# A change to a kernel

A Trainium2 kernel in raw Bass. Each change is traced through the code before it is run; then its result is given, and at the end why.

## The inputs

The reference program's inputs, by name, type and shape:

~~~text
x: float32 [32, 64, 256]
ctx_2048: float32 [32, 64, 256]
mask_BxS2_bf1: bool [32, 64]
L0_attn_wq: float32 [256, 256]
L0_attn_bq: float32 [256]
L0_attn_wk: float32 [256, 256]
L0_attn_bk: float32 [256]
L0_attn_wv: float32 [256, 256]
L0_attn_bv: float32 [256]
L0_attn_wo: float32 [256, 256]
L0_attn_bo: float32 [256]
L0_xattn_Wq: float32 [256, 256]
L0_xattn_Wk: float32 [256, 64]
L0_xattn_Wv: float32 [256, 64]
L0_xattn_Wo: float32 [256, 256]
L0_ffn_gate_w: float32 [8, 256]
L0_ffn_w_gate: float32 [8, 256, 176]
L0_ffn_w_up: float32 [8, 256, 176]
L0_ffn_w_down: float32 [8, 176, 256]
L0_ffn_shgate_w: float32 [256]
L0_ffn_shw_gate: float32 [256, 352]
L0_ffn_shw_up: float32 [256, 352]
L0_ffn_shw_down: float32 [352, 256]
~~~

## The kernel

This version passes the check below. Parts that the changes do not touch are left out, as marked.

~~~python
from contextlib import ExitStack
import numpy as np
import concourse.bass as bass
from concourse import mybir
F32 = mybir.dt.float32
U32 = mybir.dt.uint32
I32 = mybir.dt.int32
U8 = mybir.dt.uint8
BF16 = mybir.dt.bfloat16
F32R = mybir.dt.float32r
ALU = mybir.AluOpType
ACT = mybir.ActivationFunctionType
AX = mybir.AxisListType
P = 128
B, S, D = 32, 64, 256
TILES = B * S // P
KC = D // P
HEADS, DH = 16, 16
GROUPS = 4
SEQS = P // S
HALF = HEADS // 2
NE, H = 8, 176
# ... lines 23 to 33 stand in the diff
W_SHDOWN = W_SHUP + KC * HS
W_END = W_SHDOWN + 3 * D
FIRST_SPLIT = 2
W_PARTS = 12
W_PART = -(-W_END // (2 * W_PARTS)) * 2
W_ALL = W_PART * W_PARTS
STEADY = range(6, TILES - 2)
LN_EPS = 1e-5
DEN_EPS = 1e-8
BIG = float(np.finfo(np.float32).max)
def wait(eng, sem, count):
    if isinstance(count, int) and count <= 0:
        return
    eng.wait_ge(sem, count)
def has(t, ahead):
    return not isinstance(t, int) or 0 <= t + ahead < TILES
def splits(t):
    return not isinstance(t, int) or 0 <= t - FIRST_SPLIT < W_PARTS
def attention_iterations(eng, body, last, prepare):
# ... lines 53 to 60 left out
    for t in range(STEADY.stop, last):
# ... lines 62 to 66 left out
def build(nc, a, out):
    with ExitStack() as ctx:
        def sb(name, shape, dt=F32):
            return ctx.enter_context(nc.sbuf_tensor(name, shape, dt))
# ... lines 71 to 80 left out
        not_first = sb("not_first", [P, NE, TILES])
        iota_slot = sb("iota_slot", [1, SLOT_TILES])
        ones8 = sb("ones8", [P, NE])
        before = sb("before", [P, P])
        before_b = sb("before_b", [P, P], BF16)
        ones_b = sb("ones_b", [P, P], BF16)
        zeros = sb("zeros", [P, D + 1])
        w_hi = sb("w_hi", [P, W_ALL], F32R)
        w_lo = sb("w_lo", [P, W_ALL], F32R)
        x_all = sb("x_all", [P, TILES, D])
        st3 = sb("st3", [P, 6])
        mv3 = sb("mv3", [P, 2])
        neg_mean3 = sb("neg_mean3", [P, 1])
        ve3 = sb("ve3", [P, 1])
# ... lines 95 to 102 stand in the diff
        pe8 = sb("pe8", [P, TILES, NE])
        psum8 = sb("psum8", [P, TILES])
        prec8 = sb("prec8", [P, TILES])
        prob = sb("prob", [P, TILES, NE])
        prob2 = sb("prob2", [P, TILES, NE])
        is_top = sb("is_top", [P, TILES, NE])
        top = sb("top", [P, 2, TILES])
        top_e = sb("top_e", [P, TILES])
        tsum = sb("tsum", [P, TILES])
        trec = sb("trec", [P, TILES])
        w_choice = sb("w_choice", [P, 2, TILES])
        hot = sb("hot", [P, 2, TILES, NE])
        hot_b = sb("hot_b", [P, 2, TILES * NE], BF16)
        in_tile = sb("in_tile", [P, NE, TILES])
# ... lines 117 to 126 left out
        first = sb("first", [P, NE])
# ... lines 128 to 132 left out
        with ExitStack() as attention:
            def sb_attn(name, shape, dt=F32):
                return attention.enter_context(nc.sbuf_tensor(name, shape, dt))
# ... lines 136 to 163 left out
            kv_bd = sb_attn("kv_bd", [P, SEQS, 2, P + HALF])
            den = sb_attn("den", [P, 2, HALF])
            rden = sb_attn("rden", [P, 2, HALF])
            o = sb_attn("o", [P, D])
            oT = sb_attn("oT", [P, KC, P])
            ctx_sb = sb_attn("ctx_sb", [P, D])
            st2 = sb_attn("st2", [P, 6])
            mv2 = sb_attn("mv2", [P, 2])
            rs2 = sb_attn("rs2", [P, 1])
            xn2 = sb_attn("xn2", [P, D])
            xcT = sb_attn("xcT", [P, 2 * KC, P])
            q2T = sb_attn("q2T", [P, KC, P])
            k_bd = sb_attn("k_bd", [P, 2, 2, P])
            v_bd = sb_attn("v_bd", [P, 2, SEQS * GROUPS, 2, DH + 1])
            smax = sb_attn("smax", [P, HEADS])
# ... lines 179 to 184 stand in the diff
            sc = sb_attn("sc", [P, HEADS * S])
# ... lines 186 to 191 stand in the diff
        s_hh = sb("s_hh", [P, 2, 3, P], F32R)
        s_hl = sb("s_hl", [P, 2, 3, P], F32R)
        xs = sb("xs", [P, 4, D + 1])
        out_row = sb("out_row", [P, 4], U32)
        e_th = sb("e_th", [P, 2, H])
        e_gg = sb("e_gg", [P, 2, H])
        e_h = sb("e_h", [P, 2, H])
        e_hh = sb("e_hh", [HC, 2, 2, P], F32R)
        e_hl = sb("e_hl", [HC, 2, 2, P], F32R)
        e_y = sb("e_y", [P, 4, D])
        yg = sb("yg", [P, 4, 2, D])
        y1 = sb("y1", [P, 2, D])
        y2 = sb("y2", [P, 4, D])
        xs_d = nc.dram_tensor("xs_rows", (SLOT_TILES * P, D + 1), F32).ap()
        y_d = nc.dram_tensor("y_rows", (SPARE + 2 * B * S, D), F32).ap()
        ps = ctx.enter_context(nc.psum_tensor("ps", [P, 8, 512], F32))
        A0, A1, A2, A3, B0, B1, B2, B3 = range(8)
        TX, GT, UP, HT, DN, LG = 0, 1, 3, 5, 6, 7
        EX, EG, EH, ED = 0, 2, 4, 6
        names = """x_first x_rest w_self w_cross const_in ident_in heads_in mask_in ctx_in w_ffn consts_v consts_p early_exp
            ln1_st ln1_mv ln1_ve ln1_rs ln1_done xn1T_mm xn1T_ready kv_mm q_mm k1_ready ke_ready kf_ready
            v_ready q1_ready qe_ready qf_ready kvs_mm kvs_ready numden_mm den_ready rden_ready o_ready oT_mm oT_ready
            attn_mm xbo_ready x1_ready
            ln2_st ln2_mv ln2_ve ln2_rs ln2_done xcT_mm xcT_ready ckv_mm q2_mm kbd_ready vbd_ready q2T_ready
# ... lines 216 to 222 stand in the diff
            xs_in0 xs_in1 xs_in2 xs_in3
            e_xT_mm e_xh_ready e_xl_ready gu_mm e_th_ready e_gg_ready e_h_ready e_hT_mm e_hh_ready e_hl_ready
            e_down_mm e_y_ready ys_out0 ys_out1 ys_out2 ys_out3 out_rows_ready out_row_ready y_in0 y_in1 y_in2 y_in3 y1_ready y_ready
            stored0 stored1 stored2 stored3
            dve_passed pe_passed pool_passed"""
        sm = {n: sem(n) for n in names.split()}
        x_d = a["x"].rearrange("b s d -> (b s) d").rearrange("(t p) d -> p t d", p=P)
        ctx_d = a["ctx"].rearrange("b s d -> (b s) d")
# ... lines 231 to 237 stand in the diff
        @block.sync
        def _(sp):
            sp.dma_start(x_all[:, 0:2, :], x_d[:, 0:2, :]).then_inc(sm["x_first"], 16)
            sp.dma_start(ident[:, :], a["ident"]).then_inc(sm["ident_in"], 16)
            sp.dma_start(wkv[:, :, :], a["wkv"]).then_inc(sm["w_self"], 16)
            sp.dma_start(bkv[:, :], bcast(a["bkv"], 2 * D)).then_inc(sm["w_self"], 16)
            sp.dma_start(wq[:, :, :], a["wq"]).then_inc(sm["w_self"], 16)
            sp.dma_start(bq1[:, :], a["bq"]).then_inc(sm["w_self"], 16)
            sp.dma_start(own_head[:, :], a["own_head"]).then_inc(sm["heads_in"], 16)
            sp.dma_start(block_mask[:, :], a["block_mask"]).then_inc(sm["heads_in"], 16)
            sp.dma_start(x_all[:, 2:TILES, :], x_d[:, 2:TILES, :]).then_inc(sm["x_rest"], 16)
            sp.dma_start(wo[:, :, :], a["wo"]).then_inc(sm["w_cross"], 16)
            sp.dma_start(bo[:, :], bcast(a["bo"], D)).then_inc(sm["w_cross"], 16)
            sp.dma_start(ctx_sb[:, :], ctx_d[0:P, :]).then_inc(sm["ctx_in"], 16)
            sp.dma_start(xwk[:, :, :], a["xwk"]).then_inc(sm["w_cross"], 16)
            sp.dma_start(xwv[:, :, :], a["xwv"]).then_inc(sm["w_cross"], 16)
            sp.dma_start(xwq[:, :, :], a["xwq"]).then_inc(sm["w_cross"], 16)
            sp.dma_start(xwo[:, :, :], a["xwo"]).then_inc(sm["w_cross"], 16)
            sp.dma_start(row_head[:, :], a["row_head"]).then_inc(sm["mask_in"], 16)
            sp.dma_start(row_half[:, :], a["row_half"]).then_inc(sm["mask_in"], 16)
            sp.dma_start(alibi[:, :], a["alibi"]).then_inc(sm["mask_in"], 16)
# ... lines 259 to 264 stand in the diff
            sp.dma_start(not_first[:, :, :].rearrange("p e t -> p (e t)"), a["not_first"]).then_inc(sm["const_in"], 16)
            sp.dma_start(iota_slot[:, :], a["iota_slot"]).then_inc(sm["const_in"], 16)
            sp.dma_start(before[:, :], a["before"]).then_inc(sm["const_in"], 16)
            sp.wait_ge(sm["zeros_ready"], 1)
            sp.dma_start(xs_d.rearrange("(n p) d -> p n d", p=P),
                         spread(zeros[:, :].rearrange("p (o d) -> p o d", o=1), 1, SLOT_TILES)).then_inc(sm["zeroed"], 16)
            def next_ctx(t):
                sp.wait_ge(sm["xcT_mm"], t)
                sp.dma_start(ctx_sb[:, :], ctx_d[bass.ds(t * P, P), :]).then_inc(sm["ctx_in"], 16)
            def next_weights(c, half):
                wait(sp, sm["w_lo_ready"], c - 1)
                sp.dma_start(w_stage[:, half, :], a["w_ffn"][:, bass.ds(c * W_PART, W_PART)]).then_inc(sm[f"w_part{half}"], 16)
            next_ctx(1)
            next_weights(0, 0)
# ... lines 279 to 288 left out
            def load_slots(i, q):
                wait(sp, sm["e_xT_mm"], i - 3)
                wait(sp, sm["out_row_ready"], i - 3)
                sp.dma_start(xs[:, q, :], xs_d[bass.ds(i * P, P), :]).then_inc(sm[f"xs_in{q}"], 16)
# ... lines 293 to 300 left out
            def load_y(t, q):
                wait(sp, sm["y_ready"], t - 3)
                sp.dma_start(yg[:, q, :, :], y_d[bass.ds(t * 2 * P + SPARE, 2 * P), :].rearrange("(p r) d -> p r d", r=2)
# ... lines 304 to 315 left out
        def _(pool):
# ... lines 317 to 330 left out
            def rstd3(t):
                wait(pool, sm["ln3_rs"], t)
                rstd(mv3[:, 1:2], ve3[:, :], rs3[:, bass.ds(t, 1)], sm["ln3_mv"], sm["ln3_ve"], sm["ln3_rs"], t + 1)
                pool.wait_ge(sm["neg_mean_ready"], t + 1)
                pool.wait_ge(sm["ln3_rs"], t + 1)
                nc.gpsimd.tensor_tensor(nb3[:, bass.ds(t, 1)], neg_mean3[:, :], rs3[:, bass.ds(t, 1)], ALU.mult).then_inc(sm["ln3_nb"], 1)
            def add_bo(t):
                pool.wait_ge(sm["ln1_done"], t + 1)
                xt = x_all[:, bass.ds(t, 1), :].rearrange("p t d -> p (t d)")
                nc.gpsimd.tensor_tensor(xt, xt, bo[:, :], ALU.add).then_inc(sm["xbo_ready"], 1)
            def score_bias(t):
                wait(pool, sm["sc_ready"], t)
                ko = spread(key_off[:, bass.ds(t, 1), :], 1, HEADS)
# ... lines 344 to 346 left out
            def subtract_max(t):
                pool.wait_ge(sm["smax_ready"], t + 1)
                v = sc[:, :].rearrange("p (h k) -> p h k", h=HEADS)
                nc.gpsimd.tensor_tensor(v, v, spread(smax[:, :].rearrange("p (h o) -> p h o", o=1), 2, S),
                                        ALU.subtract).then_inc(sm["sub_ready"], 1)
            def split_low(c, half):
                pool.wait_ge(sm["w_hi_ready"], c + 1)
                cols = bass.ds(c * W_PART, W_PART)
                nc.gpsimd.tensor_tensor(w_lo[:, cols], w_stage[:, half, :], w_hi[:, cols].bitcast(F32),
                                        ALU.subtract).then_inc(sm["w_lo_ready"], 1)
# ... lines 357 to 371 left out
            nc.gpsimd.memset(zeros[:, :], 0.0).then_inc(sm["zeros_ready"], 1)
            rstd1(0)
            def prepare():
                pool.wait_ge(sm["w_cross"], 16 * W_CROSS)
                pool.wait_ge(sm["mask_in"], 16 * W_MASK)
                pool.wait_ge(sm["consts_v"], 8)
            attention_iterations(pool, body, TILES + 3, prepare)
            pool.wait_ge(sm["const_in"], 16 * W_CONST)
            pool.wait_ge(sm["zeroed"], 16)
            pool.wait_ge(sm["pos_ready"], 1)
            def send(t, p):
                wait(pool, sm[f"sent{p}"], 16 * (t - p))
                nc.gpsimd.tensor_copy(pos_now[:, p, :], pos[:, :, bass.ds(t, 1)].rearrange("p r t -> p (r t)")
                                      ).then_inc(sm["pos_now_ready"], 1)
                alone(pool, sm["pool_passed"])
                nc.gpsimd.tensor_copy(xn3[:, p, :, D:D + 1].rearrange("p r o -> p (r o)"),
                                      out_rows[:, bass.ds(t, 1), :].rearrange("p t r -> p (t r)")
# ... lines 389 to 393 left out
                for r in range(2):
                    nc.gpsimd.indirect_dma_start(
                        out=xs_d[:, :], out_offset=bass.IndirectOffsetOnAxis(ap=pos_now[:, p, r:r + 1], axis=0),
# ... lines 397 to 403 left out
            def scatter_out(i, q):
# ... lines 405 to 407 left out
                nc.gpsimd.indirect_dma_start(
                    out=y_d[:, :], out_offset=bass.IndirectOffsetOnAxis(ap=out_row[:, q:q + 1], axis=0),
# ... lines 410 to 417 left out
        def _(pe):
            T = nc.tensor
            def transpose_x(t):
                pe.wait_ge(sm["ln1_done"], t + 1)
                for k in range(KC):
                    mm = T.transpose(ps[:, A0, k * P:(k + 1) * P], xn1[:, k * P:(k + 1) * P], ident[:, :])
                mm.then_inc(sm["xn1T_mm"], 1)
            def project_kv(t):
                pe.wait_ge(sm["xn1T_ready"], t + 1)
                for k in range(KC):
                    mm = T.matmul(ps[:, A2, :], xn1T[:, k, :], wkv[:, k, :], start=(k == 0), stop=(k == KC - 1))
                mm.then_inc(sm["kv_mm"], 1)
            def project_q(t):
                for c in range(KC):
                    for k in range(KC):
                        mm = T.matmul(ps[:, A0, (KC + c) * P:(KC + c + 1) * P], wq[:, k, c * P:(c + 1) * P], xn1T[:, k, :],
                                      start=(k == 0), stop=(k == KC - 1))
                mm.then_inc(sm["q_mm"], 1)
            def key_value(t):
# ... lines 437 to 440 left out
                for s in range(SEQS):
                    rows = slice(s * S, (s + 1) * S)
                    for c in range(2):
                        for j in range(4):
                            g = c * 4 + j
                            mm = T.matmul(ps[32 * j:32 * j + 32, (A2, A1)[s], c * 33:c * 33 + 33],
                                          kf[rows, g * 32:g * 32 + 32], vo[rows, g, :], start=True, stop=True)
                mm.then_inc(sm["kvs_mm"], 1)
            def query_kv(t):
                pe.wait_ge(sm["kvs_ready"], t + 1)
                pe.wait_ge(sm["qf_ready"], t + 1)
                for c in range(2):
                    for s in range(SEQS):
                        mm = T.matmul(ps[s * S:(s + 1) * S, A1, c * (P + HALF):(c + 1) * (P + HALF)],
                                      qf[:, c, s * S:(s + 1) * S], kv_bd[:, s, c, :], start=True, stop=True)
                mm.then_inc(sm["numden_mm"], 1)
            def transpose_o(t):
                pe.wait_ge(sm["o_ready"], t + 1)
                for k in range(KC):
                    mm = T.transpose(ps[:, A1, k * P:(k + 1) * P], o[:, k * P:(k + 1) * P], ident[:, :])
                mm.then_inc(sm["oT_mm"], 1)
            def project_attn(t):
                pe.wait_ge(sm["oT_ready"], t + 1)
                for k in range(KC):
                    mm = T.matmul(ps[:, A1, 0:D], oT[:, k, :], wo[:, k, :], start=(k == 0), stop=(k == KC - 1))
                mm.then_inc(sm["attn_mm"], 1)
            def transpose_xc(t):
                pe.wait_ge(sm["ctx_in"], 16 * (t + 1))
                pe.wait_ge(sm["q1_ready"], 2 * (t + 2 if has(t, 1) else t + 1))
                for k in range(KC):
                    T.transpose(ps[:, A0, (KC + k) * P:(KC + k + 1) * P], ctx_sb[:, k * P:(k + 1) * P], ident[:, :])
                pe.wait_ge(sm["ln2_done"], t + 1)
                for k in range(KC):
                    mm = T.transpose(ps[:, A0, k * P:(k + 1) * P], xn2[:, k * P:(k + 1) * P], ident[:, :])
                mm.then_inc(sm["xcT_mm"], 1)
            def project_ctx(t):
                pe.wait_ge(sm["xcT_ready"], t + 1)
                wait(pe, sm["sc_ready"], t)
                for c in range(2):
                    for k in range(KC):
                        T.matmul(ps[:, B2, c * P:(c + 1) * P],
                                 xwk_rep[:, k, 2 * c:2 * c + 2, :, :].rearrange("p g h d -> p (g h d)"),
                                 xcT[:, KC + k, :], start=(k == 0), stop=(k == KC - 1))
                for s in range(SEQS):
                    for r in range(2):
                        for k in range(KC):
                            mm = T.matmul(ps[r * S:(r + 1) * S, B2, 256 + s * S:256 + (s + 1) * S],
                                          xcT[:, KC + k, s * S:(s + 1) * S], xwv[:, k, :],
# ... lines 489 to 495 stand in the diff
                                      start=(k == 0), stop=(k == KC - 1))
                mm.then_inc(sm["q2_mm"], 1)
            def scores(t, c):
                if c == 0:
                    pe.wait_ge(sm["q2T_ready"], t + 1)
                    pe.wait_ge(sm["kbd_ready"], t + 1)
                    pe.wait_ge(sm["vbd_ready"], t + 1)
                    wait(pe, sm["prT_ready"], 2 * t)
                    wait(pe, sm["logits_ready"], t - 2)
                    alone(pe, sm["pe_passed"])
                for j in range(4):
                    q = slice(32 * j, 32 * j + 32)
                    for s in range(SEQS):
                        mm = T.matmul(ps[s * S:(s + 1) * S, B0 + j, c * P:(c + 1) * P],
# ... lines 510 to 513 left out
            def transpose_probs(t):
                pe.wait_ge(sm["exp_ready"], t + 1)
                for b in range(8):
                    mm = T.transpose(ps[:, B0 + b // 4, (b % 4) * P:(b % 4 + 1) * P], pr[:, b * P:(b + 1) * P],
                                     ident[:, :])
                mm.then_inc(sm["prT_mm"], 1)
            def probs_values(t, q):
# ... lines 521 to 523 left out
                for c in range(2):
                    for j in range(4):
                        for s in range(SEQS):
                            col = (c * 4 + j) * 2 * (DH + 1)
                            mm = T.matmul(ps[s * S:(s + 1) * S, A3, col:col + 2 * (DH + 1)],
                                          prT[:, 2 * j + c, s * S:(s + 1) * S],
                                          v_bd[:, q, s * GROUPS + 2 * c + j // 2, :, :].rearrange("p h e -> p (h e)"),
                                          start=True, stop=True)
                mm.then_inc(sm["pv_mm"], 1)
            def transpose_o2(t):
                pe.wait_ge(sm["o2_ready"], t + 1)
                for k in range(KC):
                    mm = T.transpose(ps[:, A3, k * P:(k + 1) * P], o2[:, k * P:(k + 1) * P], ident[:, :])
                mm.then_inc(sm["o2T_mm"], 1)
            def project_cross(t):
                pe.wait_ge(sm["o2T_ready"], t + 1)
# ... lines 540 to 549 stand in the diff
                for k in range(KC):
# ... lines 551 to 561 stand in the diff
                    transpose_x3(t - 4)
                if has(t, -1):
                    project_ctx(t - 1)
                if has(t, 0):
                    query_kv(t)
                if has(t, 1):
                    transpose_x(t + 1)
                if has(t, -1):
                    project_q2(t - 1)
                if has(t, 0):
                    transpose_o(t)
                if has(t, 1):
                    project_kv(t + 1)
                if has(t, -4):
# ... lines 576 to 581 left out
                    project_q(t + 1)
                if has(t, -2):
                    probs_values(t - 2, q)
                if has(t, -1):
                    scores(t - 1, 0)
                if has(t, -2):
                    transpose_o2(t - 2)
                if has(t, -1):
                    scores(t - 1, 1)
                if has(t, 1):
                    key_value(t + 1)
                if has(t, 0):
                    transpose_xc(t)
                if has(t, -2):
# ... lines 596 to 605 stand in the diff
            def ranks():
                pe.wait_ge(sm["hotb_ready"], 1)
                for r in range(2):
                    T.matmul(ps[:, LG, 0:NE * TILES], before_b[:, :], hot_b[:, r, :], start=(r == 0), stop=(r == 1))
                for r in range(2):
                    mm = T.matmul(ps[:, LG, NE * TILES:2 * NE * TILES], ones_b[:, :], hot_b[:, r, :], start=(r == 0), stop=(r == 1))
                mm.then_inc(sm["rank_mm"], 1)
            def transpose_sx(t, p):
                pe.wait_ge(sm["s_x_ready"], t + 1)
                wait(pe, sm["s_xl_ready"], t)
                for k in range(KC):
                    mm = T.transpose(ps[:, TX, k * P:(k + 1) * P], xn3[:, p, 0, k * P:(k + 1) * P], ident[:, :])
                mm.then_inc(sm["s_xT_mm"], 1)
            def shared_gate_up(t, p):
                pe.wait_ge(sm["s_xl_ready"], t + 1)
                wait(pe, sm["s_h_ready"], t - 1)
                for bank, base, done in ((GT, W_SHGATE, "s_gate_mm"), (UP, W_SHUP, "s_up_mm")):
                    for k in range(KC):
                        mm = product(ps[:, bank + p, 0:HS], xh[:, p, k, :], xl[:, p, k, :], slice(0, P),
                                     slice(base + k * HS, base + (k + 1) * HS), k == 0, k == KC - 1)
                    mm.then_inc(sm[done], 1)
            def transpose_sh(t, p):
                pe.wait_ge(sm["s_h_ready"], t + 1)
                wait(pe, sm["s_hl_ready"], t)
                T.transpose(ps[:, HT, 0:P], s_h[:, p, 0:P], ident[:, :])
                T.transpose(ps[:, HT, P:2 * P], s_h[:, p, P:2 * P], ident[:, :])
                T.transpose(ps[0:HS_LAST, HT, 2 * P:3 * P], s_h[:, p, 2 * P:HS], ident[:, :]).then_inc(sm["hT_mm"], 1)
            def shared_down(t, p):
                pe.wait_ge(sm["s_hl_ready"], t + 1)
                wait(pe, sm["x3_ready"], t)
                for c in range(3):
                    rows = slice(0, P if c < 2 else HS_LAST)
                    mm = product(ps[:, DN, 0:D], s_hh[rows, p, c, :], s_hl[rows, p, c, :], rows,
                                 slice(W_SHDOWN + c * D, W_SHDOWN + (c + 1) * D), c == 0, c == 2)
# ... lines 640 to 663 left out
            def transpose_slots(i, q):
# ... lines 665 to 667 left out
                for k in range(KC):
                    mm = T.transpose(ps[:, EX + p, k * P:(k + 1) * P], xs[:, q, k * P:(k + 1) * P], ident[:, :])
                mm.then_inc(sm["e_xT_mm"], 1)
            def gate_up(i, p, e):
                pe.wait_ge(sm["e_xl_ready"], i + 1)
                wait(pe, sm["e_h_ready"], i - 1)
                for k in range(KC):
                    mm = product(ps[:, EG + p, 0:2 * H], xh[:, p, k, :], xl[:, p, k, :], slice(0, P),
                                 bass.ds(e * (KC * 2 * H) + (W_GU + k * 2 * H), 2 * H), k == 0, k == KC - 1)
                mm.then_inc(sm["gu_mm"], 1)
            def transpose_h(i, p):
                pe.wait_ge(sm["e_h_ready"], i + 1)
                wait(pe, sm["e_hl_ready"], i - 1)
                for c in range(2):
                    mm = T.transpose(ps[0:HC, EH + p, c * P:(c + 1) * P], e_h[:, p, c * HC:(c + 1) * HC], ident[:, :])
                mm.then_inc(sm["e_hT_mm"], 1)
            def expert_down(i, p, e):
                pe.wait_ge(sm["e_hl_ready"], i + 1)
                wait(pe, sm["e_y_ready"], i - 1)
                for c in range(2):
                    mm = product(ps[:, ED + p, 0:D], e_hh[:, p, c, :], e_hl[:, p, c, :], slice(0, HC),
                                 bass.ds(e * (2 * D) + (W_DOWN + c * D), D), c == 0, c == 1)
# ... lines 690 to 707 left out
        def _(act):
            A = nc.scalar
            def k_exp(t):
                act.wait_ge(sm["k1_ready"], t + 1)
                wait(act, sm["kf_ready"], t)
                A.activation(ke[:, :], k1[:, :], ACT.Exp, bias=minus_one[:, :]).then_inc(sm["ke_ready"], 1)
            def q_exp(t):
                act.wait_ge(sm["q_mm"], t + 1)
                wait(act, sm["qf_ready"], t)
                for c in range(KC):
                    A.activation(q1[:, c, :], ps[:, A0, (KC + c) * P:(KC + c + 1) * P], ACT.Identity,
                                 bias=bq1[:, c:c + 1]).then_inc(sm["q1_ready"], 1)
                act.wait_ge(sm["q1_ready"], 2 * (t + 1))
                A.activation(qe[:, :, :], q1[:, :, :], ACT.Exp, bias=minus_one[:, :]).then_inc(sm["qe_ready"], 1)
            def copy_xcT(t):
                act.wait_ge(sm["xcT_mm"], t + 1)
                wait(act, sm["q2_mm"], t)
                A.activation(xcT[:, :, :].rearrange("p c t -> p (c t)"), ps[:, A0, :], ACT.Copy).then_inc(sm["xcT_ready"], 1)
            def copy_prT(t):
                act.wait_ge(sm["prT_mm"], t + 1)
                wait(act, sm["pv_mm"], t)
                for b in range(2):
                    A.activation(prT[:, 4 * b:4 * b + 4, :].rearrange("p c t -> p (c t)"), ps[:, B0 + b, :],
                                 ACT.Copy).then_inc(sm["prT_ready"], 1)
            def scale_q2(t):
                act.wait_ge(sm["q2_mm"], t + 1)
                wait(act, sm["scores_mm"], t)
                A.activation(q2T[:, :, :].rearrange("p c t -> p (c t)"), ps[:, B3, 0:D], ACT.Copy,
                             scale=DH ** -0.5).then_inc(sm["q2T_ready"], 1)
            def copy_oT(t):
                act.wait_ge(sm["oT_mm"], t + 1)
                wait(act, sm["attn_mm"], t)
                A.activation(oT[:, :, :].rearrange("p c t -> p (c t)"), ps[:, A1, 0:D], ACT.Copy).then_inc(sm["oT_ready"], 1)
            def copy_o2T(t):
                act.wait_ge(sm["o2T_mm"], t + 1)
                wait(act, sm["xo_mm"], t)
                A.activation(o2T[:, :, :].rearrange("p c t -> p (c t)"), ps[:, A3, 0:D], ACT.Copy).then_inc(sm["o2T_ready"], 1)
            def copy_xn1T(t):
                act.wait_ge(sm["xn1T_mm"], t + 1)
                wait(act, sm["q_mm"], t)
                A.activation(xn1T[:, :, :].rearrange("p c t -> p (c t)"), ps[:, A0, 0:D], ACT.Copy).then_inc(sm["xn1T_ready"], 1)
            def score_exp(t):
                act.wait_ge(sm["sub_ready"], t + 1)
                wait(act, sm["prT_mm"], t)
                A.activation(pr[:, :], sc[:, :], ACT.Exp).then_inc(sm["exp_ready"], 1)
            def split_high(c, half):
                act.wait_ge(sm[f"w_part{half}"], 8 * (c - half) + 16)
                A.activation(w_hi[:, bass.ds(c * W_PART, W_PART)], w_stage[:, half, :], ACT.Copy).then_inc(sm["w_hi_ready"], 1)
# ... lines 756 to 765 stand in the diff
                normalise3(t, 0, 0).then_inc(sm["ln3_done"], 1)
            def k_block(t):
                act.wait_ge(sm["ckv_mm"], t + 1)
                wait(act, sm["scores_mm"], t)
                for h in range(2):
                    last = A.activation(k_bd[:, :, h, :], ps[:, B2, 0:D].rearrange("p (c t) -> p c t", c=2), ACT.Copy,
                                        scale=row_head[:, h:h + 1])
                last.then_inc(sm["kbd_ready"], 1)
            def v_block(t, q):
                wait(act, sm["pv_mm"], t - 1)
                vv = ps[:, B2, 256:384].rearrange("p (g e) -> p g e", e=DH)
                for h in range(2):
                    last = A.activation(v_bd[:, q, :, h, 0:DH], vv, ACT.Copy, scale=row_half[:, h:h + 1])
# ... lines 779 to 785 stand in the diff
                    k_block(t - 1)
                    v_block(t - 1, 1 - q)
                if has(t, -2):
                    score_exp(t - 2)
                if has(t, -1):
                    scale_q2(t - 1)
                if has(t, 0):
                    copy_oT(t)
                if splits(t):
                    split_high(t - FIRST_SPLIT, q)
                if has(t, 1):
                    k_exp(t + 1)
                if has(t, -2):
                    copy_prT(t - 2)
# ... lines 800 to 808 left out
            A.activation(early[:, :], minus_one[:, :], ACT.Exp).then_inc(sm["early_exp"], 1)
            act.wait_ge(sm["consts_v"], 4)
            def prepare():
                act.wait_ge(sm["mask_in"], 16 * W_MASK)
# ... lines 813 to 819 left out
            def shared_x_high(t, p):
                act.wait_ge(sm["s_xT_mm"], t + 1)
                wait(act, sm["s_up_mm"], t - 1)
                A.activation(xh[:, p, :, :].rearrange("p c t -> p (c t)"), ps[:, TX, 0:D], ACT.Copy).then_inc(sm["s_xh_ready"], 1)
            def shared_tanh(t, p):
                act.wait_ge(sm["s_gate_mm"], t + 1)
                wait(act, sm["s_gg_ready"], t)
                A.activation(s_th[:, :], ps[:, GT + p, 0:HS], ACT.Tanh, scale=0.5).then_inc(sm["s_th_ready"], 1)
            def sh_high(t, p):
                act.wait_ge(sm["hT_mm"], t + 1)
                wait(act, sm["s_down_mm"], t - 1)
                A.activation(s_hh[:, p, 0:2, :].rearrange("p c t -> p (c t)"), ps[:, HT, 0:2 * P], ACT.Copy)
                A.activation(s_hh[0:HS_LAST, p, 2, :], ps[0:HS_LAST, HT, 2 * P:3 * P], ACT.Copy).then_inc(sm["s_hh_ready"], 1)
# ... lines 833 to 840 left out
            act.wait_ge(sm["xT_mm"], TILES)
            shared_x(0, 0)
            shared_x(1, 1)
            act.wait_ge(sm["route_mm"], TILES)
            shared_x_high(0, 0)
            act.wait_ge(sm["logits_ready"], TILES)
            A.activation(sgt[:, :], lg[:, :, NE:NE + 1].rearrange("p t o -> p (t o)"), ACT.Tanh, scale=0.5).then_inc(sm["sgt_ready"], 1)
            act.wait_ge(sm["lgs_ready"], 1)
            A.activation(pe8[:, :, :], lgs[:, :, :], ACT.Exp).then_inc(sm["pe8_ready"], 1)
# ... lines 850 to 858 left out
            def slots_high(i, p):
                act.wait_ge(sm["e_xT_mm"], i + 1)
                A.activation(xh[:, p, :, :].rearrange("p c t -> p (c t)"), ps[:, EX + p, 0:D], ACT.Copy).then_inc(sm["e_xh_ready"], 1)
            def expert_tanh(i, p):
                act.wait_ge(sm["gu_mm"], i + 1)
                wait(act, sm["e_gg_ready"], i - 1)
                A.activation(e_th[:, p, :], ps[:, EG + p, 0:H], ACT.Tanh, scale=0.5).then_inc(sm["e_th_ready"], 1)
            def h_high(i, p):
                act.wait_ge(sm["e_hT_mm"], i + 1)
                wait(act, sm["e_down_mm"], i - 1)
                A.activation(e_hh[:, p, :, :].rearrange("p c t -> p (c t)"), ps[0:HC, EH + p, 0:2 * P], ACT.Copy).then_inc(sm["e_hh_ready"], 1)
            def copy_y(i, q):
                act.wait_ge(sm["e_down_mm"], i + 1)
                wait(act, sm[f"ys_out{q}"], 4 * (i - q))
                A.activation(e_y[:, q, :], ps[:, ED + q % 2, 0:D], ACT.Copy).then_inc(sm["e_y_ready"], 1)
# ... lines 874 to 895 left out
            def store_out(t, q):
                act.wait_ge(sm["y_ready"], t + 1)
                act.dma_start(out_d[bass.ds(t * P, P), :], y2[:, q, :]).then_inc(sm[f"stored{q}"], 16)
# ... lines 899 to 903 left out
        def _(v):
            V = nc.vector
            def xt(t):
                return x_all[:, bass.ds(t, 1), :].rearrange("p t d -> p (t d)")
# ... lines 908 to 917 left out
            def ln1_norm(t):
                v.wait_ge(sm["ln1_rs"], t + 1)
                wait(v, sm["xn1T_mm"], t)
                V.tensor_scalar(xn1[:, :], xt(t), mv1[:, 0:1], rs1[:, :], ALU.subtract, ALU.mult).then_inc(sm["ln1_done"], 1)
# ... lines 922 to 939 left out
            def block_diagonal(t):
                v.wait_ge(sm["kvs_mm"], t + 1)
                wait(v, sm["numden_mm"], t)
                for s in range(SEQS):
# ... lines 944 to 948 left out
                    last = V.tensor_tensor(kv_bd[:, s, :, P:P + HALF],
                                           spread(g[:, :, :, 32:33].rearrange("p c o e -> p c (o e)"), 2, HALF), oh, ALU.mult)
                last.then_inc(sm["kvs_ready"], 1)
# ... lines 952 to 976 left out
            def ln2_norm(t):
                v.wait_ge(sm["ln2_rs"], t + 1)
                wait(v, sm["xcT_mm"], t)
                V.tensor_scalar(xn2[:, :], xt(t), mv2[:, 0:1], rs2[:, :], ALU.subtract, ALU.mult).then_inc(sm["ln2_done"], 1)
            def score_add(t):
# ... lines 982 to 984 left out
                V.tensor_tensor(sc[:, :].rearrange("p (j c) -> p j c", j=4), ps[:, B0:B3 + 1, 0:256],
# ... lines 986 to 998 left out
                                spread(rsum[:, :].rearrange("p (h o) -> p h o", o=1), 2, DH), ALU.mult).then_inc(sm["o2_ready"], 1)
            def residual2(t):
                v.wait_ge(sm["xo_mm"], t + 1)
                V.tensor_tensor(xt(t), ps[:, A3, 0:D], xt(t), ALU.add).then_inc(sm["x2_ready"], 1)
            def ln3_stats(t):
                v.wait_ge(sm["x2_ready"], t + 1)
                alone(v, sm["dve_passed"])
                V.bn_stats(st3[:, :], xt(t)).then_inc(sm["ln3_st"], 1)
                v.wait_ge(sm["ln3_st"], t + 1)
                wait(v, sm["ln3_ve"], t)
                wait(v, sm["neg_mean_ready"], t)
                alone(v, sm["dve_passed"])
                V.bn_aggr(mv3[:, :], st3[:, :]).then_inc(sm["ln3_mv"], 1)
            def negate_mean3(t):
# ... lines 1013 to 1029 stand in the diff
                    residual2(t - 3)
                    ln3_stats(t - 3)
                if has(t, 1):
                    k_v_bias(t + 1)
                    k_feature(t + 1)
                if has(t, -3):
                    negate_mean3(t - 3)
                if has(t, -4):
                    keep_logits(t - 4)
                if has(t, 0):
                    residual1(t)
                    ln2_stats(t)
                if has(t, -2):
                    scale_values(t - 2)
# ... lines 1044 to 1060 left out
            v.wait_ge(sm["w_self"], 16 * W_SELF)
# ... lines 1062 to 1065 left out
            def prepare():
                v.wait_ge(sm["w_cross"], 16 * W_CROSS)
                v.wait_ge(sm["mask_in"], 16 * W_MASK)
# ... lines 1069 to 1071 left out
                for h in range(2):
                    V.tensor_copy(v_bd[:, :, :, h, DH:DH + 1].rearrange("p q g o -> p (q g) o"),
                                  spread(row_half[:, h:h + 1].rearrange("p (g o) -> p g o", o=1), 1, 2 * SEQS * GROUPS)
# ... lines 1075 to 1079 left out
            v.wait_ge(sm["const_in"], 16 * W_CONST)
# ... lines 1081 to 1085 left out
            def shared_x_low(t, p):
                v.wait_ge(sm["s_xh_ready"], t + 1)
                V.tensor_tensor(xl[:, p, :, :].rearrange("p c t -> p (c t)"), ps[:, TX, 0:D],
                                xh[:, p, :, :].rearrange("p c t -> p (c t)").bitcast(F32), ALU.subtract).then_inc(sm["s_xl_ready"], 1)
# ... lines 1090 to 1098 left out
            v.wait_ge(sm["route_mm"], TILES)
            shared_x_low(0, 0)
            v.wait_ge(sm["logits_ready"], TILES)
            chained(V.tensor_reduce(nmx[:, :], lg[:, :, 0:NE], AX.X, ALU.max))
            V.tensor_tensor(lgs[:, :, :], lg[:, :, 0:NE], by_expert(nmx[:, :]), ALU.subtract).then_inc(sm["lgs_ready"], 1)
# ... lines 1104 to 1131 left out
            chained(V.tensor_tensor(first[:, :], cum[:, :], til[:, :], ALU.subtract))
            chained(V.tensor_tensor(upto[:, :, :], upto[:, :, :], in_tile[:, :, :], ALU.subtract))
            chained(V.scalar_tensor_tensor(out=rowf[:, :, :], in0=by_tile(first[:, :]), scalar=float(P),
# ... lines 1135 to 1146 left out
            def shared_h(t, p):
# ... lines 1148 to 1153 left out
                V.scalar_tensor_tensor(out=s_h[:, p, :], in0=s_gg[:, :], scalar=sg4[:, bass.ds(t, 1)], in1=ps[:, UP + p, 0:HS],
                                       op0=ALU.mult, op1=ALU.mult).then_inc(sm["s_h_ready"], 1)
            def sh_low(t, p):
                v.wait_ge(sm["s_hh_ready"], t + 1)
                V.tensor_tensor(s_hl[:, p, 0:2, :].rearrange("p c t -> p (c t)"), ps[:, HT, 0:2 * P],
                                s_hh[:, p, 0:2, :].rearrange("p c t -> p (c t)").bitcast(F32), ALU.subtract)
                V.tensor_tensor(s_hl[0:HS_LAST, p, 2, :], ps[0:HS_LAST, HT, 2 * P:3 * P],
                                s_hh[0:HS_LAST, p, 2, :].bitcast(F32), ALU.subtract).then_inc(sm["s_hl_ready"], 1)
# ... lines 1162 to 1185 left out
            def slots_low(i, p):
                v.wait_ge(sm["e_xh_ready"], i + 1)
                V.tensor_tensor(xl[:, p, :, :].rearrange("p c t -> p (c t)"), ps[:, EX + p, 0:D],
                                xh[:, p, :, :].rearrange("p c t -> p (c t)").bitcast(F32), ALU.subtract).then_inc(sm["e_xl_ready"], 1)
# ... lines 1190 to 1197 left out
            def h_low(i, p):
                v.wait_ge(sm["e_hh_ready"], i + 1)
                V.tensor_tensor(e_hl[:, p, :, :].rearrange("p c t -> p (c t)"), ps[0:HC, EH + p, 0:2 * P],
                                e_hh[:, p, :, :].rearrange("p c t -> p (c t)").bitcast(F32), ALU.subtract).then_inc(sm["e_hl_ready"], 1)
            def rows_out(i, q):
                v.wait_ge(sm[f"xs_in{q}"], 4 * (i - q) + 16)
                wait(v, sm[f"ys_out{q}"], 4 * (i - q))
                V.tensor_tensor(out_row[:, q:q + 1], xs[:, q, D:D + 1], spare_rows[:, bass.ds(i, 1)], ALU.max
# ... lines 1206 to 1225 left out
            def combine(t, q):
                p = q % 2
                v.wait_ge(sm[f"y_in{q}"], 4 * (t - q) + 16)
                V.scalar_tensor_tensor(out=y1[:, p, :], in0=yg[:, q, 0, :], scalar=w_choice[:, 0, bass.ds(t, 1)], in1=xt(t),
# ... lines 1230 to 1232 left out
                V.scalar_tensor_tensor(out=y2[:, q, :], in0=yg[:, q, 1, :], scalar=w_choice[:, 1, bass.ds(t, 1)], in1=y1[:, p, :],
# ... lines 1234 to 1240 left out
def kernel(**inputs):
    import concourse.bacc as _bacc
    from concourse import mybir as _mybir
    from concourse.bass_utils import run_bass_kernel_spmd as _run
    i = {k: np.asarray(v) for k, v in inputs.items()}
    def chunks(w, c=KC):
        return np.ascontiguousarray(w.reshape(c, w.shape[0] // c, w.shape[1]).transpose(1, 0, 2))
    def experts(w, c):
        return np.ascontiguousarray(w.reshape(NE, c, w.shape[1] // c, w.shape[2]).transpose(2, 0, 1, 3))
    pos = np.arange(P)
    slopes = (2.0 ** (-8.0 / HEADS * np.arange(1, HEADS + 1))).astype(np.float32)
    order = [c * 8 + j * 2 + h for j in range(4) for c in range(2) for h in range(2)]
    rel = (np.arange(S)[None, :] - (pos % S)[:, None]).astype(np.float32)
    alibi = slopes[order][None, :, None] * rel[:, None, :]
# ... lines 1255 to 1263 stand in the diff
    w_ffn[:HS_LAST, W_SHDOWN + 2 * D:W_END] = i["L0_ffn_shw_down"][2 * P:]
    arrays = {
        "x": i["x"], "ctx": i["ctx_2048"], "mask": i["mask_BxS2_bf1"].view(np.uint8),
        "ident": np.eye(P, dtype=np.float32),
        "own_head": (pos[:, None] // DH == np.arange(HALF)[None, :]).astype(np.float32),
        "block_mask": (pos[:, None] // DH == pos[None, :] // DH).astype(np.float32),
        "row_head": ((pos[:, None] % 32) // DH == np.arange(2)[None, :]).astype(np.float32),
        "row_half": (pos[:, None] // S == np.arange(2)[None, :]).astype(np.float32),
        "alibi": np.ascontiguousarray(alibi.reshape(P, HEADS * S)),
        "out_rows": (2 * (np.arange(TILES)[None, :, None] * P + pos[:, None, None]) + np.arange(2) + SPARE).astype(np.float32),
        "spare_rows": (np.arange(SLOT_TILES)[None, :] * P + pos[:, None]).astype(np.float32),
        "rev8": np.tile(NE - np.arange(NE, dtype=np.float32), (P, 1)),
        "not_first": np.tile((np.arange(NE * TILES) % TILES > 0).astype(np.float32), (P, 1)),
        "iota_slot": np.arange(SLOT_TILES, dtype=np.float32)[None],
        "before": (pos[:, None] < pos[None, :]).astype(np.float32),
        "wq": chunks(i["L0_attn_wq"].T), "wkv": chunks(np.concatenate([i["L0_attn_wk"].T, i["L0_attn_wv"].T], 1)),
        "wo": chunks(i["L0_attn_wo"].T),
        "bq": np.ascontiguousarray(i["L0_attn_bq"].reshape(KC, P).T),
# ... lines 1282 to 1287 stand in the diff
    args, feeds = {}, {}
    for name, arr in arrays.items():
        feeds[f"in_{name}_dram"] = arr
        args[name] = nc.dram_tensor(f"in_{name}_dram", arr.shape, _mybir.dt.from_np(arr.dtype), kind="ExternalInput").ap()
    out = nc.dram_tensor("out_0_dram", (B, S, D), F32, kind="ExternalOutput").ap()
    build(nc, args, out)
    r = _run(nc, [feeds], core_ids=[0])
    return r.results[0]["out_0_dram"]
~~~

## The check

Each version is built for the chip and then run in the instruction-level simulator with its race detector on. The run must end, and the outputs must be finite and agree with the reference within bounds. A version can fail by a data race, a semaphore race, a deadlock, NaN or inf, wrong values, a read of memory that it has not written, or a refusal by the build. The simulator fills memory that was never written with NaN and refuses most reads of bytes that still belong to an earlier tile.

## Change 1, to the kernel above

~~~diff
--- before.py
+++ after.py
@@ -23,11 +23,10 @@
 HC = H // 2
 HS = 352
 HS_LAST = HS - 2 * P
-ROUTE = NE + 2
+ROUTE = NE + 1
 SLOT_TILES = 2 * TILES + NE
 SPARE = SLOT_TILES * P
-W_ROUTE = 0
-W_GU = W_ROUTE + KC * ROUTE
+W_GU = 0
 W_DOWN = W_GU + NE * KC * 2 * H
 W_SHGATE = W_DOWN + NE * 2 * D
 W_SHUP = W_SHGATE + KC * HS
@@ -95,8 +94,6 @@
         rs3 = sb("rs3", [P, TILES])
         nb3 = sb("nb3", [P, TILES])
         xn3 = sb("xn3", [P, 2, 2, D + 1])
-        xh = sb("xh", [P, 2, KC, P], F32R)
-        xl = sb("xl", [P, 2, KC, P], F32R)
         lg = sb("lg", [P, TILES, NE + 1])
         nmx = sb("nmx", [P, TILES])
         lgs = sb("lgs", [P, TILES, NE])
@@ -179,6 +176,8 @@
             rsum = sb_attn("rsum", [P, HEADS])
             o2 = sb_attn("o2", [P, D])
             o2T = sb_attn("o2T", [P, KC, P])
+            w_route = sb_attn("w_route", [P, KC, ROUTE])
+            xn3T = sb_attn("xn3T", [P, KC, P])
             alibi = sb_attn("alibi", [P, HEADS * S])
             key_off = sb_attn("key_off", [P, TILES, S])
             bias_t = sb_attn("bias_t", [P, HEADS * S])
@@ -186,6 +185,8 @@
             pr = sb_attn("pr", [P, HEADS * S])
             prT = sb_attn("prT", [P, 8, P])
             w_stage = sb_attn("w_stage", [P, 2, W_PART])
+        xh = sb("xh", [P, 2, KC, P], F32R)
+        xl = sb("xl", [P, 2, KC, P], F32R)
         s_th = sb("s_th", [P, HS])
         s_gg = sb("s_gg", [P, HS])
         s_h = sb("s_h", [P, 2, HS])
@@ -216,7 +217,7 @@
             scores_mm bias_ready sc_ready smax_ready sub_ready exp_ready rsum_ready o2_ready o2T_mm
             prT_mm prT_ready pv_mm o2T_ready xo_mm x2_ready
             w_part0 w_part1 w_hi_ready w_lo_ready zeros_ready zeroed
-            ln3_st ln3_mv neg_mean_ready ln3_ve ln3_rs ln3_nb ln3_done xT_mm xh_ready xl_ready route_mm logits_ready
+            ln3_st ln3_mv neg_mean_ready ln3_ve ln3_rs ln3_nb ln3_done xT_mm xn3T_ready route_mm logits_ready
             routing lgs_ready pe8_ready sgt_ready sg4_ready hotb_ready rank_mm pos_ready pos_now_ready slots_ready sent0 sent1
             s_x_ready s_xT_mm s_xh_ready s_xl_ready s_gate_mm s_up_mm
             s_th_ready s_gg_ready s_h_ready hT_mm s_hh_ready s_hl_ready s_down_mm x3_ready
@@ -231,7 +232,7 @@
         out_d = out.rearrange("b s d -> (b s) d")
         def bcast(vec, n):
             return bass.AP(vec.tensor, vec.offset, [[0, P], [1, n]])
-        W_SELF, W_CROSS, W_MASK, W_CONST = 4, 6, 3 + SEQS, 6
+        W_SELF, W_CROSS, W_MASK, W_CONST = 4, 6, 3 + SEQS, 7
         def alone(eng, passed):
             eng.sem_inc(passed, 1)
         block = ctx.enter_context(nc.Block())
@@ -259,6 +260,7 @@
             for s in range(SEQS):
                 src = bass.AP(a["mask"].tensor, a["mask"].offset + s * S, [[0, S], [SEQS * S, TILES], [1, S]])
                 sp.dma_start(mask_u8[s * S:(s + 1) * S, :, :], src).then_inc(sm["mask_in"], 16)
+            sp.dma_start(w_route[:, :, :], a["w_route"]).then_inc(sm["const_in"], 16)
             sp.dma_start(out_rows[:, :, :], a["out_rows"]).then_inc(sm["const_in"], 16)
             sp.dma_start(spare_rows[:, :], a["spare_rows"]).then_inc(sm["const_in"], 16)
             sp.dma_start(rev8[:, :], a["rev8"]).then_inc(sm["const_in"], 16)
@@ -489,7 +491,7 @@
                                           start=(k == 0), stop=(k == KC - 1))
                 mm.then_inc(sm["ckv_mm"], 1)
             def project_q2(t):
-                wait(pe, sm["xl_ready"], t - 2)
+                wait(pe, sm["xn3T_ready"], t - 2)
                 for c in range(KC):
                     for k in range(KC):
                         mm = T.matmul(ps[:, B3, c * P:(c + 1) * P], xwq[:, k, c * P:(c + 1) * P], xcT[:, k, :],
@@ -540,10 +542,6 @@
                 for k in range(KC):
                     mm = T.matmul(ps[:, A3, 0:D], o2T[:, k, :], xwo[:, k, :], start=(k == 0), stop=(k == KC - 1))
                 mm.then_inc(sm["xo_mm"], 1)
-            def product(out_ap, hi, lo, rows, cols, first, last):
-                for lhs, rhs, st, en in ((hi, w_hi, first, False), (hi, w_lo, False, False), (lo, w_hi, False, last)):
-                    mm = T.matmul(out_ap, lhs, rhs[rows, cols], start=st, stop=en)
-                return mm
             def transpose_x3(t):
                 pe.wait_ge(sm["ln3_done"], t + 1)
                 pe.wait_ge(sm["sc_ready"], min(t + 3, TILES) if isinstance(t, int) else t + 3)
@@ -551,11 +549,10 @@
                     mm = T.transpose(ps[:, B3, k * P:(k + 1) * P], xn3[:, 0, 0, k * P:(k + 1) * P], ident[:, :])
                 mm.then_inc(sm["xT_mm"], 1)
             def router(t):
-                pe.wait_ge(sm["xl_ready"], t + 1)
+                pe.wait_ge(sm["xn3T_ready"], t + 1)
                 pe.wait_ge(sm["vbd_ready"], min(t + 4, TILES) if isinstance(t, int) else t + 4)
                 for k in range(KC):
-                    mm = product(ps[:, B2, 0:ROUTE], xh[:, 0, k, :], xl[:, 0, k, :], slice(0, P),
-                                 slice(W_ROUTE + k * ROUTE, W_ROUTE + (k + 1) * ROUTE), k == 0, k == KC - 1)
+                    mm = T.matmul(ps[:, B2, 0:ROUTE], xn3T[:, k, :], w_route[:, k, :], start=(k == 0), stop=(k == KC - 1))
                 mm.then_inc(sm["route_mm"], 1)
             def body(t, q):
                 if has(t, -4):
@@ -596,10 +593,15 @@
                     project_cross(t - 2)
             def prepare():
                 pe.wait_ge(sm["w_cross"], 16 * W_CROSS)
+                pe.wait_ge(sm["const_in"], 16 * W_CONST)
                 pe.wait_ge(sm["consts_v"], 8)
             pe.wait_ge(sm["ident_in"], 16)
             pe.wait_ge(sm["w_self"], 16 * W_SELF)
             attention_iterations(pe, body, TILES + 4, prepare)
+            def product(out_ap, hi, lo, rows, cols, first, last):
+                for lhs, rhs, st, en in ((hi, w_hi, first, False), (hi, w_lo, False, False), (lo, w_hi, False, last)):
+                    mm = T.matmul(out_ap, lhs, rhs[rows, cols], start=st, stop=en)
+                return mm
             pe.wait_ge(sm["w_lo_ready"], W_PARTS)
             pe.wait_ge(sm["x2_ready"], TILES)
             pe.wait_ge(sm["logits_ready"], TILES)
@@ -756,10 +758,10 @@
             def normalise3(t, p, r):
                 return A.activation(xn3[:, p, r, 0:D], x_all[:, bass.ds(t, 1), :].rearrange("p t d -> p (t d)"), ACT.Identity,
                                     bias=nb3[:, bass.ds(t, 1)], scale=rs3[:, bass.ds(t, 1)])
-            def x_high(t):
+            def copy_xn3T(t):
                 act.wait_ge(sm["xT_mm"], t + 1)
                 wait(act, sm["route_mm"], t)
-                A.activation(xh[:, 0, :, :].rearrange("p c t -> p (c t)"), ps[:, B3, 0:D], ACT.Copy).then_inc(sm["xh_ready"], 1)
+                A.activation(xn3T[:, :, :].rearrange("p c t -> p (c t)"), ps[:, B3, 0:D], ACT.Copy).then_inc(sm["xn3T_ready"], 1)
             def ln3_norm(t):
                 act.wait_ge(sm["ln3_nb"], t + 1)
                 wait(act, sm["xT_mm"], t)
@@ -779,7 +781,7 @@
                 last.then_inc(sm["vbd_ready"], 1)
             def body(t, q):
                 if has(t, -4):
-                    x_high(t - 4)
+                    copy_xn3T(t - 4)
                 if has(t, 1):
                     copy_xn1T(t + 1)
                 if has(t, -1):
@@ -1013,17 +1015,11 @@
                 v.wait_ge(sm["ln3_mv"], t + 1)
                 wait(v, sm["ln3_nb"], t)
                 V.tensor_scalar(neg_mean3[:, :], mv3[:, 0:1], -1.0, None, ALU.mult).then_inc(sm["neg_mean_ready"], 1)
-            def x_low(t):
-                v.wait_ge(sm["xh_ready"], t + 1)
-                V.tensor_tensor(xl[:, 0, :, :].rearrange("p c t -> p (c t)"), ps[:, B3, 0:D],
-                                xh[:, 0, :, :].rearrange("p c t -> p (c t)").bitcast(F32), ALU.subtract).then_inc(sm["xl_ready"], 1)
             def keep_logits(t):
                 v.wait_ge(sm["route_mm"], t + 1)
-                V.tensor_copy(lg[:, bass.ds(t, 1), :].rearrange("p t e -> p (t e)"), ps[:, B2, 0:NE + 1]
+                V.tensor_copy(lg[:, bass.ds(t, 1), :].rearrange("p t e -> p (t e)"), ps[:, B2, 0:ROUTE]
                               ).then_inc(sm["logits_ready"], 1)
             def body(t, q):
-                if has(t, -4):
-                    x_low(t - 4)
                 if has(t, 0):
                     divide(t)
                 if has(t, -3):
@@ -1255,9 +1251,6 @@
     w_ffn = np.zeros((P, W_ALL), np.float32)
     w_ffn[:, W_GU:W_DOWN] = experts(np.concatenate([i["L0_ffn_w_gate"], i["L0_ffn_w_up"]], 2), KC).reshape(P, -1)
     w_ffn[:HC, W_DOWN:W_SHGATE] = experts(i["L0_ffn_w_down"], 2).reshape(HC, -1)
-    pad = np.zeros((D, 1), np.float32)
-    w_ffn[:, W_ROUTE:W_GU] = chunks(np.concatenate(
-        [i["L0_ffn_gate_w"].T, i["L0_ffn_shgate_w"][:, None], pad], 1)).reshape(P, -1)
     w_ffn[:, W_SHGATE:W_SHUP] = chunks(i["L0_ffn_shw_gate"]).reshape(P, -1)
     w_ffn[:, W_SHUP:W_SHDOWN] = chunks(i["L0_ffn_shw_up"]).reshape(P, -1)
     w_ffn[:, W_SHDOWN:W_SHDOWN + 2 * D] = chunks(i["L0_ffn_shw_down"][:2 * P]).reshape(P, -1)
@@ -1282,6 +1275,7 @@
         "bkv": np.concatenate([i["L0_attn_bk"], i["L0_attn_bv"]]), "bo": i["L0_attn_bo"],
         "xwq": chunks(i["L0_xattn_Wq"]), "xwk": chunks(i["L0_xattn_Wk"]), "xwv": chunks(i["L0_xattn_Wv"]),
         "xwo": chunks(i["L0_xattn_Wo"]),
+        "w_route": chunks(np.concatenate([i["L0_ffn_gate_w"].T, i["L0_ffn_shgate_w"][:, None]], 1)),
         "w_ffn": w_ffn,
     }
     nc = _bacc.Bacc("TRN2", target_bir_lowering=False, num_devices=1)
~~~

### Trace

1. Hunks in diff order.
- Constants: `ROUTE` 10→9, `W_ROUTE` gone, `W_GU = 0`.
- `xh`, `xl` leave the persistent SBUF region.
- `w_route` [P,2,9] and `xn3T` [P,2,128] enter the attention scope as fp32.
- `xh`, `xl` are allocated again after that scope.
- Names: `xh_ready xl_ready` become `xn3T_ready`.
- `W_CONST` 6→7, with one more SP DMA on `const_in`.
- `project_q2` waits on `xn3T_ready`.
- `product` moves below the attention loop.
- `router` uses plain fp32 matmuls into B2 and waits on `xn3T_ready`.
- PE `prepare` waits on `const_in`.
- ACT: `x_high` becomes `copy_xn3T`. DVE: `x_low` is removed, and `keep_logits` copies `0:ROUTE`.
- Host: route columns leave `w_ffn`, and a `w_route` array appears.

2. Weight layout. `W_DOWN` = 8·2·2·176 = 5632. `W_SHGATE` = 5632+4096 = 9728. `W_SHUP` = 10432, `W_SHDOWN` = 11136, `W_END` = 11904. `W_PART` = ceil(11904/24)·2 = 992 and `W_ALL` = 992·12 = 11904. The last part ends exactly at `W_END`. Each host block has the matching width, for example 8·2·352 = 5632 for gate and up. The moving slices of the expert gate and up products start at `e*704 + k*352`, which agrees with the host order (e, c, columns).

3. Space. The persistent region loses 4096 B for `xh`/`xl` and 2·24·4 = 192 B for `w_hi`/`w_lo`. Attention gains 72+1024 B and loses 16 B in `w_stage`. The attention peak falls by about 3200 B, and the later region's end falls by 192 B. Both peaks shrink.

4. `const_in` count. The printed DMAs are `w_route`, `out_rows`, `spare_rows`, `rev8`, `not_first`, `iota_slot` and `before`: seven, giving 112 = 16·7. Pool, DVE and PE all wait for `16 * W_CONST`, the full total, so no partial count is consumed. Could the new PE wait close a cycle? All seven DMAs precede `sp.wait_ge(sm["zeros_ready"], 1)` and `next_ctx(1)` in SP's stream, and nothing before them waits. They complete without PE.

5. `w_route` before its first read. The first reader is `router(0)` at iteration 4. `prepare` also holds the `w_cross` wait needed by `project_ctx(0)` at iteration 1; its calling line is left out, but its work is needed before cross attention. The wait in `prepare` therefore stands before the router. The host shape is chunks of (256, 9) → (128, 2, 9), equal to the tile.

6. `router` operands. `xn3T[:, k, :]` is 128×128 fp32 in SBUF, `w_route[:, k, :]` is 128×9 fp32, and the output is 9 fp32 columns of B2. Both operands are fp32, as in `project_kv`. Does the odd width 9 matter? The former pad column went with F32R operands; plain fp32 is used here, and `numden` and `key_value` matmuls already use odd widths such as 33. Flags run start at k=0 and stop at k=1 with no other group open in B2 at that point: `vbd_ready` ≥ t'+4 means `v_block(t'+3)` has read the bank.

7. Values. fp32 replaces a three-product split of the same operands, so the logits stay at least as accurate. `lg` has width NE+1 = 9, equal to `ROUTE`. No column is left unwritten.

8. `xn3T` lifecycle.
- `copy_xn3T(0)`: `xT_mm` ≥ 1, no route wait, then `xn3T_ready` = 1. `router(0)` waits for 1.
- `copy_xn3T(1)`: `wait(act, sm["route_mm"], 1)` holds the overwrite until `router(0)` has finished.
- Last tile 15: waits `xT_mm` ≥ 16 and `route_mm` ≥ 15, which is produced one iteration earlier.
PE issues `transpose_x3(t-4)` first and ACT copies first in its body, so the order is not circular.

9. B3 after the lost DVE read. In iteration t, `project_q2(t-1)` waits `xn3T_ready` ≥ t-3. That is exactly the completion of `copy_xn3T(t-4)`, now B3's only reader of the transpose. At t=4 the count is 1; at t=10 it is 7; at t=16 it is 13. Before `transpose_x3(t-4)` writes B3, `sc_ready` ≥ t-1 says `score_add(t-2)` has read it. ACT's copy therefore overlaps no DVE or PE access to that bank.

10. B2. `router(t-4)` writes it, `keep_logits(t-4)` reads it after `route_mm`, and the next PE writer `scores(t-1, 0)` waits `logits_ready` ≥ t-3. That is count 1 at t=4, closed.

11. Waits that leave with `x_low`. It made DVE wait `xh_ready` ≥ t-3, which transitively placed ACT's iteration t-1 before DVE's iteration t. Could an omitted DVE wait have leaned on it, for example `k_v_bias(t+1)` overwriting something ACT reads? `x_low` existed only for t ≥ 4, while iterations 1 to 3 have the same distance-one dependencies for the t+1, t, t-1 and t-2 stages, and they passed without it. The t-3 stage first repeats at t=4: `ln3_stats(1)` waits `ln3_ve` and `neg_mean_ready` explicitly, `negate_mean3(1)` waits `ln3_nb`, and `residual2(1)` waits `xo_mm`. None of them needs `xh_ready`.

12. New aliasing of `xh`. It now starts at the base of the former attention region, over buffers in omitted lines. Its first write is `shared_x_high(0, 0)`: `s_xT_mm` ≥ 1 and `route_mm` ≥ TILES. `s_xT_mm` comes from `transpose_sx`, and PE first passes `w_lo_ready` ≥ 12, `x2_ready` ≥ 16 and `logits_ready` ≥ 16. `keep_logits(15)` belongs to the last DVE attention iteration. By the Trainium skill's PSUM page, VectorE and ScalarE queues are strict FIFO and matmuls complete in program order, so earlier DVE and PE readers are done. ACT's own readers precede the increment of `s_x_ready`, which `transpose_sx` waits for before it gives `s_xT_mm`.

13. Pool and DMA against the same bytes. Pool's last attention results feed on through `ln3_nb` → `ln3_done` → `xT_mm` → `route_mm`, and its weight split through `w_lo_ready`. Input DMAs have been consumed, and the weight stage is covered by `w_lo_ready`. Program order alone does not order Pool's cores, but each result here is signalled by its own semaphore.

14. `xl`. Its first write, `shared_x_low(0, 0)`, waits `s_xh_ready` ≥ 1, which inherits step 12. Its place ahead of DVE's own `logits_ready` wait is harmless for that reason. Later buffers such as `s_th` keep their addresses within the 192 B shift, while attention buffers move beneath them. The printed writes of these later buffers belong to phases behind the same PE gate.

15. Names. `product` is now defined before the calls that follow the loop, and `router` no longer uses it. No printed line still names `xh_ready`, `xl_ready` or `W_ROUTE`. Unprinted lines are not judged.

16. Weighing. Space, counts, shapes and bank ownership all close. The riskiest new access is ACT's first write of `xh` over former attention memory, closed by PE's `pe.wait_ge(sm["logits_ready"], TILES)` with its neighbours ahead of `transpose_sx`. Next is the vanished DVE wait, closed by iterations 1 to 3 and the explicit ln3 waits. The forecast is a pass.

Verdict before the run: it passes the check (chance of passing: 90 in 100).

### Result

The version failed with a data race.

~~~text
PsumBankConflict: PSUM bank conflict (core 0): PE WRITE(ps) and the earlier DVE READ(ps) both use PSUM bank 6, partitions 0-31, and nothing orders them: the earlier instruction is DVE instruction #439 and engine PE is only synchronized with DVE instructions through #438.
Prior Instruction I-6729 : DVE TensorCopy wait:S[route_mm]>=15 out=[dt.float32@lg_set+126:[[144, 128], [1, 9]]] in=[dt.float32@ps_set+3072:[[4096, 128], [1, 9]]]  update:S[logits_ready]++1
Current Instruction I-2124 :  PE Matmult wait:S[vbd_ready]>=16 out=[dt.float32@ps_set+3072:[[4096, 128], [1, 9]]] in=[dt.float32@w_route_set:[[18, 128], [1, 9]], dt.float32@xn3T_set:[[256, 128], [1, 128]]] start_tensor_calc=True stop_tensor_calc=False tile_size=(128, 128) tile_position=(0, 0) 
~~~

## Trying a fix

The message's DVE read is `keep_logits(14)` (`route_mm` >= 15), which copies bank 6, B2. The PE write is `router(15)`; its `vbd_ready` >= 16 is the capped count. DVE handles tile 14 in iteration 18, after `negate_mean3(15)`. The chain through `ln3_done`, `xT_mm` and `xn3T_ready` therefore reaches PE without it. The old `xl_ready` >= 16 came from `x_low(15)` in DVE iteration 19, behind that read; the changed wait in `router` lost this order. `scores(t-1, 0)` requires `logits_ready` >= t-3 only through iteration 16, so its last count is 13. For `router(14)`, the `o2_ready` wait of `transpose_o2(15)` likely covers `keep_logits(13)`. A repair must order each `router(t)` after `keep_logits(t-1)`. Waiting in `router` itself covers every tile, including the drain. The other changed wait, in `project_q2`, guards B3, whose transpose now has only the ACT reader.

~~~diff
--- before.py
+++ after.py
@@ -551,4 +551,5 @@
             def router(t):
                 pe.wait_ge(sm["xn3T_ready"], t + 1)
+                wait(pe, sm["logits_ready"], t)
                 pe.wait_ge(sm["vbd_ready"], min(t + 4, TILES) if isinstance(t, int) else t + 4)
                 for k in range(KC):
~~~

`router(15)` now waits for `logits_ready` >= 15, the increment of the read in the message; `router(0)` skips the wait. No cycle appears: `keep_logits(t-1)` needs `route_mm` >= t from the previous PE iteration, and the old `xl_ready` wait demanded a later DVE point. No space or total changes. The main remaining risk is a later fault, hidden by this one, where `xh` and `xl` reuse attention memory over left-out buffers. PE's full `logits_ready` wait makes that unlikely. Chance of passing: 88 in 100.

The patched version passed the check.

The pass bears out that ordering `router(15)` after DVE's bank read closes the reported race; it does not prove the hedged remark about `router(14)`, and the patched version was not run on a chip. The patch cures the fault and keeps the plain fp32 router. Through t=17 the new wait repeats what `scores` already demanded one iteration earlier. At t=19 it gives up only an overlap of that read with the write. A wait just before `router`'s matmuls would serve equally.

## Why change 1 failed

The rule comes from the message and the Trainium skill's PSUM page: a TensorE write and a VectorE read of one bank and quadrant must be ordered. Before the change, the order came from a later DVE instruction's increment, which told PE that the bank read ahead of it in the queue was over. On a chip an overlap raises `PSUM_COLLISION` and can spoil the logits. Whether the timing overlaps was not run.

The trace in hindsight. Step 10 went wrong: "the next PE writer `scores(t-1, 0)` waits `logits_ready` ≥ t-3. That is count 1 at t=4, closed." It ran the first trip only. `if has(t, -1)` stops `scores` after t=16, while PE's loop runs to `TILES + 4`; at t=19 the next writer is `router(15)` itself. The printed parts of that trip show no `logits_ready` wait in the failing version; the patched version has one.

Step 6 closed B2 with `vbd_ready`, which speaks for ACT's reads, and did not ask about the DVE read. Its remark on odd widths is also wrong for the `numden_mm` matmuls of `query_kv`, which are `P + HALF` = 136 columns wide; those of `key_value` have width 33. That slip has no part in the failure.

Step 11 listed what left with `x_low`, but only the wait on `xh_ready`. It missed the increment of `xl_ready`, by which DVE's queue position reached PE. It argued from iterations 1 to 3 and did not run the drain. Its "None of them needs `xh_ready`" answered the wrong question. Step 16 repeated the error of step 10 with "bank ownership all close".

The weight sums of step 2 hold, and so does step 3's conclusion that both peaks shrink.

To carry over. When a stage is removed from a software pipeline, check what its increment told the waiting engine about earlier work on the stage's own queue. Do so for every trip, the last drain trips included, where waits inside other stages no longer run.
